# A change to a kernel

A Trainium2 kernel in raw Bass. Each change is traced through the code before it is run; then its result is given, and at the end why.

## The inputs

The reference program's inputs, by name, type and shape:

~~~text
x: float32 [8, 112, 512]
ctx_1024: float32 [8, 375, 256]
L0_attn_wq: float32 [512, 512]
L0_attn_wk: float32 [512, 512]
L0_attn_wv: float32 [512, 512]
L0_attn_wo: float32 [512, 512]
L0_xattn_Wq: float32 [512, 2048]
L0_xattn_Wk: float32 [256, 2048]
L0_xattn_Wv: float32 [256, 2048]
L0_xattn_Wo: float32 [2048, 512]
L0_xattn_gq: float32 [128]
L0_xattn_gk: float32 [128]
L0_ffn_gate_w: float32 [8, 512]
L0_ffn_gate_bias: float32 [8]
L0_ffn_shared_gw: float32 [1408, 512]
L0_ffn_shared_dw: float32 [512, 704]
L0_ffn_up_w: float32 [8, 704, 512]
L0_ffn_down_w: float32 [8, 512, 352]
~~~

## The kernel

This version passes the check below. Parts that the changes do not touch are left out, as marked.

~~~python
from contextlib import ExitStack
import concourse.bass as bass
from concourse import mybir
F32 = mybir.dt.float32
F32R = mybir.dt.float32r
U32 = mybir.dt.uint32
ALU = mybir.AluOpType
ACT = mybir.ActivationFunctionType
AX_X = mybir.AxisListType.X
P = 128
BANK = 512
B, T, D = 8, 112, 512
TOK = B * T
DC = D // P
HALF = B // 2
HT = HALF * T
# ... lines 17 to 19 left out
SA_HEADS, SA_DH, WINDOW = 16, 32, 64
# ... lines 21 to 23 left out
XA_HEADS, XA_DH = 16, 128
KV, CD = 375, 256
CC = CD // P
KT_N = 3
KT = KV // KT_N
KVP = KV + 1
PAIRS = XA_HEADS // 2
PW = 2 * XA_DH
# ... lines 32 to 45 stand in the diff
    eng.wait_ge(sem, i * per + n)
def run_slots(eng, slot, head, lag, groups):
# ... lines 48 to 55 left out
def round_high(pool, hi, raw, zero):
    zeros = zero[0:raw.shape[0], 0:1]
    if len(raw.shape) == 3:
        zeros = zeros.unsqueeze(2)
    return pool.tensor_tensor(hi, raw, zeros.broadcast_to(list(raw.shape)), ALU.add)
def three_products(pe, out, st_hi, st_lo, mv_hi, mv_lo, first, last):
    pe.matmul(out, st_hi, mv_hi, start=first, stop=False)
    pe.matmul(out, st_lo, mv_hi, start=False, stop=False)
    return pe.matmul(out, st_hi, mv_lo, start=False, stop=last)
def layer_norm_stages(env, sem, x, rows, tiles, groups=1):
    st, mv, rstd, half = env["ln_stats"], env["ln_mv"], env["ln_rstd"], env["neg_half"]
    ends = [tiles * (g + 1) // groups for g in range(groups)]
    def stat(dve, t):
        dve.bn_stats(st[0:rows, t, :], x[0:rows, t, :]).then_inc(sem["ln_stat"], 1)
        dve.wait_ge(sem["ln_stat"], t + 1)
        dve.bn_aggr(mv[0:rows, t, :], st[0:rows, t, :]).then_inc(sem["ln_mean"], 1)
    def power(pool, g):
# ... lines 73 to 75 left out
        pool.tensor_scalar(part, mv[0:rows, start:end, 1], LN_EPS, None, ALU.add).then_inc(sem["ln_eps"], 1)
        pool.wait_ge(sem["ln_eps"], g + 1)
        pool.tensor_tensor(part, part, half[0:rows, start:end], ALU.pow).then_inc(sem["ln_pow"], 1)
# ... lines 79 to 83 left out
def turn_stages(nc, env, sem, norm_done, banks):
    resid, hi, lo, ident = env["resid"], env["xT_hi"], env["xT_lo"], env["ident"]
    n = len(banks)
    views = [bank[:, 0:DC * P].rearrange("p (c t) -> p c t", c=DC) for bank in banks]
# ... lines 88 to 94 left out
    def high(act, t):
        act.wait_ge(sem["turned"], t + 1)
        act.copy(hi[:, :, t * P:(t + 1) * P], views[t % n]).then_inc(sem["turn_hi"], 1)
    def low(dve, t):
# ... lines 99 to 109 left out
def land_views(nc):
    def views(user, wanted):
        with ExitStack() as es:
            return {n: es.enter_context(nc.sbuf_tensor(f"{user}_{n}", [P] + shape, dt))[:] for n, shape, dt in wanted}
    v = views("land_xa", [("ctx", [B, 2 * CC, KV], F32R), ("wk_raw", [CC, PW], F32),
                          ("wk_hi", [CC, PW], F32R), ("wk_lo", [CC, PW], F32R), ("wq_raw", [DC, PW], F32),
                          ("wq_hi", [DC, PW], F32R), ("wq_lo", [DC, PW], F32R)])
# ... lines 117 to 124 stand in the diff
    wanted = [("qT_hi", [2, TOK], F32R), ("qT_lo", [2, TOK], F32R), ("q_sq", [2, HT], F32), ("k_sq", [KT_N * PW], F32),
              ("k_hat", [KT_N * PW], F32), ("kT_place", [2 * 2 * KVP], F32), ("nat_raw", [2, KT_N * CD], F32)]
    with ExitStack() as es:
        v = {n: es.enter_context(nc.sbuf_tensor("front_" + n, [P] + shape, dt))[:] for n, shape, dt in wanted}
        for n, shape in (("front_banks", [2, BANK]), ("k01_ps", [BANK])):
            v[n] = es.enter_context(nc.psum_tensor("front_" + n, [P] + shape, F32))[:]
        return v
def expert_views(nc):
    F, E, NB = F32, EXPERTS, SLOT_TILES
    pad = 2 * 2 * TOK + 2 * HT + 2 * 2 * KVP + 2 * KT_N * PW - 2 * HC * TOK - 4 * HT
    front = [("h_hi", [HC, TOK], F32R), ("h_lo", [HC, TOK], F32R), ("silu_g", [2, HT], F), ("h_full", [2, HT], F), ("pad", [pad], F),
# ... lines 136 to 138 left out
    blocks = [("x_nat", [2, D], F), ("xb_hi", [D], F32R), ("xb_lo", [D], F32R),
# ... lines 140 to 143 left out
              ("ends", [E], F), ("starts", [E], F), ("passed", [NB, E], F), ("owner_f", [NB], F), ("owner", [NB], U32),
              ("slots_f", [2 * TILES], F), ("slots", [2 * TILES], U32)]
# ... lines 146 to 152 stand in the diff
                v.setdefault(n, es.enter_context(nc.psum_tensor(f"ex_{raw}_{n}", [P] + shape, F32))[:])
    v["logitsT"] = v["logitsT"][0:2 * E]
    v["gate_hi"], v["gate_lo"] = v["gate_hl"][:, :, 0], v["gate_hl"][:, :, 1]
    return v
def self_attention(nc, env, xT, x, ctxT, wvT, w_quads, w_pairs, ctx_nat, gains):
    N = QUADS * B
    LOWEST = -3.0e38
    resid, xT_hi, xT_lo, ident = env["resid"], env["xT_hi"], env["xT_lo"], env["ident"]
    ctx, wv_hi, wv_lo = env["ctx"], env["wv_hi"], env["wv_lo"]
    SPAN = HALF + 1
    with ExitStack() as es:
        def sb(name, shape, dt=F32):
# ... lines 165 to 171 left out
        xT_raw = sb("xT_raw", [P, DC, TOK])
# ... lines 173 to 182 left out
        y_ps = ps("y_ps", [P, BANK])
        proj_ps = ps("proj_ps", [P, BANK])
        names = """x_loaded ctx_loaded wo_loaded xT_hi_done xT_lo_done wv_hi_done wv_lo_done consts_set ctx_hi_done ctx_lo_done
            wo_hi_done wo_lo_done v_ready v_copied proj_ready proj_copied scores_ready max_ready shifted_done
# ... lines 187 to 193 stand in the diff
        turn, turn_high, turn_low = turn_stages(nc, env, sem, sem["ln_done"], [proj_ps])
        block = es.enter_context(nc.Block())
        k_view = scores_ps[0:KT, 1:1 + KT_N, 0:PW]
        q_view = [scores_ps[:, 0, 0:HT], probsT_ps[:, 0:HT]]
# ... lines 198 to 203 left out
        PROJ_SLOTS = {0: (4, 7), 1: (7, 10), 2: (10, 15), 3: (15, 16)}
        ctx_slots = {7: 0, 11: 1, 15: 2, 19: 3, 27: 4, 29: 5}
        wo_slots = {3: 0, 4: 1, 5: 2, 6: 3}
        def wait(eng, name, n):
            if n > 0:
                eng.wait_ge(sem[name], n)
# ... lines 210 to 215 left out
        def copies_in(s):
            first, last = PROJ_SLOTS.get(s - 1, (0, 0))
            late = [last - 1] if last > first else []
            first, last = PROJ_SLOTS.get(s, (0, 0))
# ... lines 220 to 222 left out
        def places(buf, q, b):
# ... lines 224 to 226 left out
            at = b % HALF
# ... lines 228 to 231 left out
        def tile_cols(t):
            at = t * P - (HALF * T if t >= HALF else 0)
# ... lines 234 to 244 left out
        def ctx_part(k):
            half, b = divmod(k, HALF)
            return ctx_raw[:, :, b * KV:(b + 1) * KV], half
        @block.sync
        def _(sp):
            def load_w(w, q):
                wait(sp, w + "_lo_done", q - 1)
                sp.dma_start(w_raw[:, q % 2, WHICH[w], :], w_quads[q, :, WHICH[w], :]).then_inc(sem[f"{w}_{q % 2}_loaded"], 16)
# ... lines 253 to 259 stand in the diff
            load_w("wk", 1)
# ... lines 261 to 265 left out
            sp.dma_start(wo_raw, w_quads[:, :, 2, :].rearrange("q p n -> p q n")).then_inc(sem["wo_loaded"], 16)
            sp.dma_start(resid[:], x).then_inc(sem["x_loaded"], 16)
            sp.wait_ge(sem["xT_lo_done"], 2 * DC)
            sp.dma_start(ctx_raw, ctxT[:, :, 0:HALF * KV]).then_inc(sem["ctx_loaded"], 16)
            sp.wait_ge(sem["wo_lo_done"], QUADS)
            sp.dma_start(env["wk_raw"].rearrange("p a n -> p (a n)"), w_pairs[0, :, 4 * PW:6 * PW]).then_inc(first["wk_loaded"], 16)
            sp.dma_start(env["wq_raw"].rearrange("p a n -> p (a n)"), w_pairs[0, :, 0:4 * PW]).then_inc(first["wq_loaded"], 16)
            sp.dma_start(env["gain_in"][:], gains).then_inc(first["gains_loaded"], 16)
            sp.wait_ge(sem["ctx_lo_done"], HALF)
            sp.dma_start(ctx_raw, ctxT[:, :, HALF * KV:B * KV]).then_inc(sem["ctx_loaded"], 16)
            sp.wait_ge(sem["exp_done"], N)
            sp.dma_start(env["nat_raw"][0:KT, 0], ctx_nat[0, :, 0, :]).then_inc(first["nat_raw_0_loaded"], 16)
        @block.gpsimd
        def _(pool):
            pool.memset(ident[:], 0.0).then_inc(sem["consts_set"], 1)
            pool.memset(mask[:], 0.0).then_inc(sem["consts_set"], 1)
            pool.memset(env["neg_half"][:], -0.5).then_inc(sem["consts_set"], 1)
            pool.memset(env["ones"][:], 1.0).then_inc(sem["consts_set"], 1)
            pool.memset(env["zero"][:], 0.0).then_inc(sem["consts_set"], 1)
            pool.memset(env["sum_eps"][:], XA_DH * RMS_EPS).then_inc(sem["consts_set"], 1)
            pool.wait_ge(sem["consts_set"], 6)
            pool.affine_select(out=ident[:], in_=ident[:], compare_op=ALU.not_equal, fill=1.0, base=0,
                               pattern=[[-1, P]], channel_multiplier=1).then_inc(sem["consts_set"], 1)
            pool.affine_select(out=mask[0:T], in_=mask[0:T], compare_op=ALU.is_ge, fill=MASKED, base=WINDOW // 2,
                               pattern=[[0, QUAD], [-1, T]], channel_multiplier=1).then_inc(sem["consts_set"], 1)
            def power(t):
# ... lines 292 to 295 left out
                pool.tensor_tensor(part, part, half[:, t:t + 1], ALU.pow).then_inc(sem["ln_pow"], 1)
# ... lines 297 to 336 left out
            for k in (6, 7):
                part, _ = ctx_part(k)
# ... lines 339 to 342 left out
        def _(act):
            def split_hi(w, q):
                wait(act, f"{w}_{q % 2}_loaded", 16 * (q // 2 + 1))
                if q >= 2:
                    wait(act, "proj_ready", all_proj(q - 2))
                act.copy(qk_hi[:, q % 2, WHICH[w], :], w_raw[:, q % 2, WHICH[w], :]).then_inc(sem[w + "_hi_done"], 1)
            def copy_projection(n):
# ... lines 350 to 352 left out
                act.copy((qT, kT)[k][:, q, g * HT:(g + 1) * HT], src).then_inc(sem["proj_copied"], 1)
            def copy_values(b):
                wait(act, "v_ready", b + 1)
                wait(act, "o_ready", QUADS * (b - 2))
                act.copy(V[0:T, b % 3, :], proj_ps[0:T, :]).then_inc(sem["v_copied"], 1)
# ... lines 358 to 366 stand in the diff
                act.copy(wv_hi[:, c, :], wv_raw[:, c, :]).then_inc(sem["wv_hi_done"], 1)
# ... lines 368 to 378 left out
            def outputs_high(u):
                b, q = divmod(u, QUADS)
                wait(act, "o_ready", u + 1)
                if b >= HALF:
                    wait(act, "y_ready", QUADS * (b - 3) + q - 3)
                act.copy(places(oT_hi, q, b), o_copies(u)).then_inc(sem["oT_hi_done"], 1)
            def copy_probsT(u):
                wait(act, "probsT_ready", u + 1)
                wait(act, "o_ready", u - 1)
                act.copy(probsT[0:T, u % 2, :], probsT_ps[0:T, 0:QUAD * T]).then_inc(sem["probsT_copied"], 1)
            def context_high(k):
# ... lines 390 to 393 left out
                act.copy(ctx[:, k, 0:CC, :], part).then_inc(sem["ctx_hi_done"], 1)
            def queries_out(h):
                act.wait_ge(first["q_ready"], h + 1)
                act.activation(qT_hi[:, h, 0:HT], q_view[h], ACT.Copy, scale=env["gain"][:, 0:1]).then_inc(first["q_hi_done"], 1)
# ... lines 398 to 447 left out
        def _(dve):
# ... lines 449 to 494 left out
            def context_low(k):
                part, _ = ctx_part(k)
# ... lines 497 to 562 left out
        def _(pe):
# ... lines 564 to 576 left out
            def values(b, chunks):
# ... lines 578 to 581 left out
                cols = slice(b * T, (b + 1) * T)
                for c in chunks:
                    wait(pe, "wv_lo_done", c + 1)
                    mm = three_products(pe, proj_ps[0:T, :], xT_hi[:, c, cols], xT_lo[:, c, cols],
# ... lines 586 to 591 stand in the diff
                for n in range(4):
                    wait(pe, "xT_lo_done", 2 * c + PROJ[n][1] + 1)
                    mm = project(scores_ps[:, n], n, c, c == 0, c == DC - 1)
# ... lines 595 to 601 stand in the diff
                wait(pe, "max_ready", QUAD * u)
                cols = slice(b * T, (b + 1) * T)
                for r in range(QUAD):
                    rows = slice(r * SA_DH, (r + 1) * SA_DH)
                    mm = pe.matmul(scores_ps[0:T, r, 0:T], qT[rows, q, cols], kT[rows, q, cols], start=True, stop=True)
# ... lines 607 to 623 left out
            def output_product(u):
# ... lines 625 to 631 left out
                three_products(pe, y_ps[:], oT_hi[:, q, tile_cols(t)], oT_lo[:, q, tile_cols(t)], wo_part(qk_hi, q),
                               wo_part(qk_lo, q), q == 0, q == QUADS - 1).then_inc(sem["y_ready"], 1)
# ... lines 634 to 692 left out
            for t in range(2):
                cols = slice(t * KT, (t + 1) * KT)
                for c in range(CC):
                    mm = three_products(pe, env["k01_ps"][0:KT, t * PW:(t + 1) * PW], ctx[:, 1, c, cols], ctx[:, 1, CC + c, cols],
# ... lines 697 to 707 stand in the diff
    ctx = env["ctx"]
    norm, ahead = env["cross_norm"], env["ex_first"]
    ln_stat, ln_power, ln_apply = layer_norm_stages(env, norm, resid, P, TILES, groups=TILES)
    with ExitStack() as es:
        def sb(name, shape, dt=F32):
            return es.enter_context(nc.sbuf_tensor("xa_" + name, shape, dt))
        def ps(name, shape):
            return es.enter_context(nc.psum_tensor("xa_" + name, shape, F32))
        v = expert_views(nc)
# ... lines 717 to 726 stand in the diff
        top_w, total, mix, over, run = v["top_w"], v["total"], v["mix"], v["over"], v["run"]
        n_tiles, ends, starts, passed = v["n_tiles"], v["ends"], v["starts"], v["passed"]
        owner_f, owner, slots_f, slots = v["owner_f"], v["owner"], v["slots_f"], v["slots"]
        gu_ps, et_ps, ey_ps = v["gu_ps"], v["et_ps"], v["ey_ps"]
        sb("front", [P, FRONT])
# ... lines 732 to 755 left out
        y_ps = ps("y_ps", [P, BANK])
# ... lines 757 to 761 left out
        sem = {n: es.enter_context(nc.semaphore("xa_" + n)) for n in names}
        sem.update(env["xa_first"])
# ... lines 764 to 768 left out
        names_x += [f"x_{k}_loaded" for k in range(2)] + [f"y_{k}_stored" for k in range(2)]
        names_x += [f"scattered_{t}" for t in range(TILES)]
        names_x += [f"got_{k}" for k in range(2 * TILES)]
        xs = {n: es.enter_context(nc.semaphore("ex_" + n)) for n in names_x + LN_SEMS}
        xs.update(env["ex_first"])
# ... lines 774 to 779 stand in the diff
            return 0 if u == 0 else TILES + u - 1
        SPARE = (LAST_U - 2) % RING
        def got_at(n):
            return got[:, n, :] if n < 6 else raw[SPARE][:, (n - 6) * D:(n - 5) * D]
# ... lines 784 to 787 left out
        def split_hi(pool, i, q, name, raw, hi, done, per, count):
            hold(pool, sem[name + "_loaded"], i, 16, 16 * (q + 1))
            hold(pool, sem[done], i, per, count)
            round_high(pool, hi[:], raw[:], env["zero"]).then_inc(sem[name + "_hi_done"], 1)
        def split_lo(dve, i, q, name, raw, hi, lo):
            hold(dve, sem[name + "_hi_done"], i, 1, q + 1)
            dve.tensor_tensor(lo[:], raw[:], hi[:].bitcast(F32), ALU.subtract).then_inc(sem[name + "_lo_done"], 1)
# ... lines 795 to 815 left out
        def joined_cols(j):
            at = j % HALF * 2 * T
# ... lines 818 to 827 left out
        def _(sp):
# ... lines 829 to 840 left out
            def load_weights(q, name):
                raw, cols = {name: (raw, cols) for raw, name, cols in loads}[name]
                if not isinstance(q, int) or q > 0:
                    sp.wait_ge(sem[name + "_lo_done"], q)
                sp.dma_start(raw[:, :, :].rearrange("p a n -> p (a n)"), w_pairs[q, :, cols]).then_inc(sem[name + "_loaded"], 16)
# ... lines 846 to 864 left out
            sp.dma_start(gate_w, gateT).then_inc(xs["gate_loaded"], 16)
            sp.dma_start(gate_b, gate_bias.partition_broadcast(P)).then_inc(xs["gate_loaded"], 16)
            sp.wait_ge(sem["nat_1_stored"], 16 * HALF)
            load_nat(1, 0, B + 1)
            sp.wait_ge(xs["consts_set"], 1)
# ... lines 870 to 882 left out
            sp.dma_start(raw[0][:, UP], w_units[UNIT_A, :, UP]).then_inc(xs["up_0_loaded"], 16)
            load_nat(2, 0, N - B + 2)
            sp.wait_ge(sem["k_ready"], 2 * (N - B + 3))
            sp.dma_start(raw[0][:, DOWN], w_units[UNIT_A, :, DOWN]).then_inc(xs["down_0_loaded"], 16)
            for u in range(N - B + 3, N):
                load_nat(u % B, 0, u)
            def load_up(u, unit):
                if u == RING:
                    sp.wait_ge(xs["up_lo_v"], 2)
# ... lines 892 to 908 stand in the diff
                    sp.wait_ge(xs["xb_turned"], j - 1)
                sp.dma_start(x_nat[:, j % 2, :], sorted_x[j * P:(j + 1) * P, :]).then_inc(xs[f"x_{j % 2}_loaded"], 16)
            def store_y(j):
                sp.wait_ge(xs["y_taken"], TILES + j + 1)
                sp.dma_start(sorted_y[j * P:(j + 1) * P, :], y_sb[:, j % 2, :]).then_inc(xs[f"y_{j % 2}_stored"], 16)
            for u in (1, 2):
                unit = unit_of(u)
# ... lines 916 to 939 left out
        def _(pool):
# ... lines 941 to 971 left out
            def slot(s, i):
# ... lines 973 to 1001 left out
                if s == B + 2:
                    pool.memset(y_sb[:, 0, :], 0.0).then_inc(xs["consts_set"], 1)
# ... lines 1004 to 1014 left out
            query_scale(0, 0, HALF)
# ... lines 1016 to 1024 stand in the diff
                ln_apply(pool, t)
# ... lines 1026 to 1034 left out
            pool.memset(h_blk[:, HID:HPAD], 0.0).then_inc(xs["consts_set"], 1)
# ... lines 1036 to 1038 left out
            for t in range(TILES):
                for k in range(2):
                    at = k * TILES + t
# ... lines 1042 to 1047 left out
            for n in range(GATHERS):
                t, k = divmod(n, 2)
                at = k * TILES + t
                pool.indirect_dma_start(got_at(n), None, sorted_y,
                                        bass.IndirectOffsetOnAxis(ap=slots[:, at:at + 1], axis=0)).then_inc(xs[f"got_{n}"], 16)
# ... lines 1053 to 1055 left out
        def _(act):
            def queries_out(i, p):
# ... lines 1058 to 1061 left out
                act.activation(q_sq[:, h, :], y_ps[:, 0:HT], ACT.Square).then_inc(sem["q_sq_done"], 1)
            def slot(s, i):
# ... lines 1064 to 1083 left out
                if 0 <= u < B:
                    act.wait_ge(sem[f"nat_raw_{u % 2}_loaded"], 16 * (u // 2 + 1))
# ... lines 1086 to 1088 left out
                    act.copy(nat[0:KT, u % 2, 0], nat_raw[0:KT, u % 2]).then_inc(sem["nat_hi_done"], 1)
                u = s - 2
                if 0 <= u < N:
                    hold(act, sem["probsT_ready"], i, B, u + 1)
                    hold(act, sem["c_ready"], i, B, u)
                    act.copy(probsT_hi[0:KT], turn_ps[0:KT, :, 0:KT_N * T]).then_inc(sem["probsT_hi_done"], 1)
# ... lines 1095 to 1104 left out
                if j is not None:
                    hold(act, sem["o_ready"], i, HALF, j + 1)
                    hold(act, sem["y_ready"], i, TILES, TILES * (j // HALF - 1) + min(2 * (j % HALF) + 2, TILES))
                    act.copy(oT_hi[:, :, joined_cols(j)], o_view).then_inc(sem["oT_hi_done"], 1)
# ... lines 1109 to 1111 left out
                if s in (N - 4, N - 3):
                    act.wait_ge(xs["up_0_loaded"], 16)
                    act.wait_ge(sem["k_ready"], 2 * s)
                    for c in (0, 1) if s == N - 4 else (2, 3):
                        act.copy(up_hi[:, c, :], raw[0][:, c * CHUNK:(c + 1) * CHUNK]).then_inc(xs["up_hi_done"], 1)
            act.wait_ge(sem["gain_ready"], 1)
            run_slots(act, slot, HEAD, 0, PAIRS)
            def up_high(u):
# ... lines 1120 to 1144 stand in the diff
                    act.wait_ge(xs["up_ready"], UPS + j)
                act.copy(xb_hi[:], et_ps[:, 0, :]).then_inc(xs["xb_hi_done"], 1)
            def context_high(u):
# ... lines 1148 to 1150 left out
                act.copy(cT_hi[:, :, :, u % 2 * T:(u % 2 + 1) * T], c_view).then_inc(sem["cT_hi_done"], 1)
            def probs_high(u):
                act.wait_ge(sem["probsT_ready"], u + 1)
                act.wait_ge(sem["c_ready"], u)
                act.copy(probsT_hi[0:KT], turn_ps[0:KT, :, 0:KT_N * T]).then_inc(sem["probsT_hi_done"], 1)
            def output_high(j, view):
                act.wait_ge(sem["o_ready"], j + 1)
                act.copy(oT_hi[:, :, joined_cols(j)], view).then_inc(sem["oT_hi_done"], 1)
# ... lines 1159 to 1161 left out
            act.copy(kT_hi[:, :, 0:KV], turn_ps[:, :, 0:KV]).then_inc(sem["kT_hi_done"], 1)
# ... lines 1163 to 1175 left out
            act.wait_ge(sem["y_ready"], TILES * (PAIRS - 1) + TILES - 2)
# ... lines 1177 to 1211 left out
        def _(dve):
# ... lines 1213 to 1219 left out
            def square_sum(i, s, second):
# ... lines 1221 to 1223 left out
                at = KT_N * T if second else KVP
# ... lines 1225 to 1248 left out
                    hold(dve, sem["y_ready"], i, TILES, tiles_by(u))
# ... lines 1250 to 1311 left out
            first_square_sums()
# ... lines 1313 to 1321 stand in the diff
                if j >= 1:
                    dve.wait_ge(xs["up_ready"], UPS + j)
# ... lines 1324 to 1330 stand in the diff
                count[0] += 1
# ... lines 1332 to 1374 left out
            def weigh():
# ... lines 1376 to 1380 left out
                step(dve.reciprocal(total[:, 1, :], total[:, 0, :]))
# ... lines 1382 to 1401 stand in the diff
                dve.wait_ge(xs["y_ready"], n + 1)
                if base == 0:
                    dve.wait_ge(xs[f"scattered_{t}"], 32)
                if base > 0:
                    dve.wait_ge(xs["combined"], 2 * t + 2)
                dve.tensor_tensor(resid[:, t, :], resid[:, t, :], ey_ps[:, n % 2, :], ALU.add).then_inc(xs["y_taken"], 1)
            def take(j):
                n = TILES + j
                dve.wait_ge(xs["y_ready"], n + 1)
# ... lines 1411 to 1414 left out
                dve.tensor_copy(y_sb[:, j % 2, :], ey_ps[:, n % 2, :]).then_inc(xs["y_taken"], 1)
# ... lines 1416 to 1436 left out
            def add(t, bank):
                dve.wait_ge(sem["y_ready"], TILES * (PAIRS - 1) + t + 1)
# ... lines 1439 to 1527 left out
        def _(pe):
# ... lines 1529 to 1544 left out
            def turn_squares(i, s, second):
# ... lines 1546 to 1548 left out
                at, b = KT_N * T if second else KVP, m % 2 * 2 + second
# ... lines 1550 to 1591 left out
            def slot(s, i):
# ... lines 1593 to 1599 left out
                if 0 <= u < N:
# ... lines 1601 to 1604 left out
                    for h in range(2):
                        for t in range(KT_N):
                            at = (2 * t + h) * XA_DH
# ... lines 1608 to 1620 left out
                        mm.then_inc(sem["y_ready"], 1)
# ... lines 1622 to 1688 left out
            def places():
# ... lines 1690 to 1695 left out
                              picked[:, t, :].unsqueeze(1).broadcast_to([P, later, E]), start=False, stop=(t == TILES - 2))
                pe.matmul(et_ps[:, 1, 0:TILES * E], every[:], picked[:].rearrange("p t e -> p (t e)"), start=True,
# ... lines 1698 to 1712 stand in the diff
                mm.then_inc(xs["up_ready"], 1)
            def dense_down(unit, t, base):
                n = base + t
                if t == 0:
                    pe.wait_ge(xs["down_lo_done"], unit + 1)
                    pe.wait_ge(xs["h_lo_done"], unit * UPS + HC)
                if t == HT // P:
                    pe.wait_ge(xs["h_lo_done"], unit * UPS + UPS)
# ... lines 1721 to 1730 stand in the diff
                if j >= 1:
                    pe.wait_ge(xs["xb_lo_done"], j)
                for c in range(DC):
                    mm = pe.transpose(et_ps[:, 0, c * P:(c + 1) * P], x_nat[:, j % 2, c * P:(c + 1) * P], ident[:])
                mm.then_inc(xs["xb_turned"], 1)
            def block_up(j):
# ... lines 1737 to 1741 left out
                for d in range(DC):
                    x_hi, x_lo = xb_hi[:, d * P:(d + 1) * P], xb_lo[:, d * P:(d + 1) * P]
                    for half in range(2):
                        w = slice(half * HID, (half + 1) * HID)
                        w_lo = slice(d * CHUNK + half * HID, d * CHUNK + (half + 1) * HID)
# ... lines 1747 to 1756 left out
            def block_down(j):
                u, n = j + 1, TILES + j
                pe.wait_ge(xs["hT_done"], j + 1)
                pe.wait_ge(xs[f"down_{u % RING}_loaded"], 16 * (u // RING + 1))
# ... lines 1761 to 1765 left out
                mm.then_inc(xs["y_ready"], 1)
# ... lines 1767 to 1771 left out
                mm.then_inc(sem["y_ready"], 1)
# ... lines 1773 to 1784 left out
            for h in range(2):
                for t in range(KT_N):
                    at = (2 * t + h) * XA_DH
# ... lines 1788 to 1842 left out
            pe.wait_ge(xs["consts_set"], 2)
            for j in range(NB):
# ... lines 1845 to 1848 left out
                    dense_down(0, TILES - 1, 0)
# ... lines 1850 to 1857 stand in the diff
            block_down(NB - 1)
            for k in range(1, UPS):
# ... lines 1860 to 1866 stand in the diff
    with ExitStack() as es:
        def sb(name, shape, dt=F32):
            return es.enter_context(nc.sbuf_tensor(name, shape, dt))
        env = {
            "resid": sb("resid", [P, TILES, D]),
            "xT_hi": sb("xT_hi", [P, DC, TOK], F32R),
            "xT_lo": sb("xT_lo", [P, DC, TOK], F32R),
            "ident": sb("ident", [P, P]),
            "neg_half": sb("neg_half", [P, 8]),
            "ones": sb("ones", [P, 2]),
            "zero": sb("zero", [P, 1]),
            "ln_stats": sb("ln_stats", [P, B, 6]),
            "ln_mv": sb("ln_mv", [P, B, 2]),
            "ln_rstd": sb("ln_rstd", [P, B]),
        }
        env["gain_in"], env["gain"] = sb("gain_in", [P, 2]), sb("gain", [P, 1])
        env.update(land_views(nc))
        sb("land", [P, LAND_XA])
        for n in ("k_ss", "k_ms", "k_inv", "sum_eps"):
            env[n] = sb(n, [P, 2 * KT_N])
        env.update(front_views(nc))
# ... lines 1888 to 1894 stand in the diff
    from concourse.bass_utils import run_bass_kernel_spmd
    a = {k: np.asarray(v) for k, v in inputs.items()}
    def chunks(w):
        return w.reshape(w.shape[0] // P, P, w.shape[1]).transpose(1, 0, 2)
# ... lines 1899 to 1901 left out
    for q in range(QUADS):
        rows = slice(q * P, (q + 1) * P)
# ... lines 1904 to 1906 left out
    for q in range(PAIRS):
        cols = slice(q * PW, (q + 1) * PW)
        pairs.append(np.concatenate([chunks(a["L0_xattn_Wq"][:, cols]).reshape(P, -1),
                                     chunks(a["L0_xattn_Wk"][:, cols]).reshape(P, -1),
                                     chunks(a["L0_xattn_Wv"][:, cols]).reshape(P, -1),
                                     chunks(a["L0_xattn_Wo"][cols]).reshape(P, -1)], axis=1))
    shared_gw, shared_dw = a["L0_ffn_shared_gw"], a["L0_ffn_shared_dw"]
    def unit(up, down):
# ... lines 1915 to 1924 stand in the diff
        "ctxT": chunks(ctx.reshape(B * KV, CD).T),
        "ctx_nat": ctx.reshape(B // 2, 2, KT_N, KT, CD).transpose(0, 3, 1, 2, 4).reshape(B // 2, KT, 2, KT_N * CD),
        "wvT": chunks(a["L0_attn_wv"].T),
        "w_quads": np.stack(quads),
        "w_pairs": np.stack(pairs),
        "gains": np.stack([a["L0_xattn_gq"], a["L0_xattn_gk"]], axis=1),
# ... lines 1931 to 1936 stand in the diff
    aps = [nc.dram_tensor(k, v.shape, mybir.dt.from_np(v.dtype), kind="ExternalInput").ap() for k, v in arrays.items()]
    out = nc.dram_tensor("out", (B, T, D), F32, kind="ExternalOutput").ap()
    decoder_layer(nc, *aps, out)
    r = run_bass_kernel_spmd(nc, [arrays], core_ids=[0])
    return r.results[0]["out"]
~~~

## The check

Each version is built for the chip and then run in the instruction-level simulator with its race detector on. The run must end, and the outputs must be finite and agree with the reference within bounds. A version can fail by a data race, a semaphore race, a deadlock, NaN or inf, wrong values, a read of memory that it has not written, or a refusal by the build. The simulator fills memory that was never written with NaN and refuses most reads of bytes that still belong to an earlier tile.

## Change 1, to the kernel above

~~~diff
--- before.py
+++ after.py
@@ -32,14 +32,17 @@
 XA_SCALE = float(XA_DH) ** -0.5
 EXPERTS, HID, SHARED = 8, 352, 704
 UNITS_E = EXPERTS + SHARED // HID
-HID_TILES = [(0, P), (P, P), (2 * P, HID - 2 * P)]
-HC = len(HID_TILES)
+HC = -(-HID // P)
 UPS = 2 * HC
 TILES = TOK // P
 UNIT_W = DC * 2 * HID + HC * D
 CHUNK = 2 * HID
 SLOT_TILES = 2 * TOK // P + EXPERTS - 1
 HPAD = HC * P
+WIDE = 2 * HPAD
+WIDE_W = DC * WIDE + HC * D
+HALF_P = P // 2
+FIRST_HID = SHARED - HPAD
 def hold(eng, sem, i, per, n):
     if isinstance(i, int) and i * per + n <= 0:
         return
@@ -117,8 +120,9 @@
     v.update(views("land_sa", [("pad", [LAND_CTX], F32), ("w_raw", [2, 2, D], F32), ("wv_raw", [DC, D], F32)]))
     v.update(views("land_wv", [("half", [LAND_CTX // 2], F32), ("wv_hi", [DC, D], F32R), ("wv_lo", [DC, D], F32R)]))
     v.update(views("land_low", [("low_0", [UNIT_W], F32R)]))
-    v.update(views("land_ex", [("raw_0", [UNIT_W], F32), ("up_hi", [DC, CHUNK], F32R), ("up_lo", [DC, CHUNK], F32R),
+    v.update(views("land_ex", [("raw_0", [UNIT_W], F32), ("up_wide", [DC, WIDE], F32R), ("up_lo", [DC, CHUNK], F32R),
                                ("down_hi", [HC * D], F32R), ("down_lo", [HC * D], F32R), ("got", [6, D], F32)]))
+    v["up_hi"] = v["up_wide"][:, :, 0:CHUNK]
     return v
 FRONT = 2 * 2 * TOK + 2 * HT + 2 * KT_N * PW
 def front_views(nc):
@@ -146,7 +150,7 @@
     v = {}
     for raw, dt in (("raw", F32), ("low", F32R)):
         with ExitStack() as es:
-            for n, shape, kind in front + [(raw, [2, UNIT_W], dt)] + blocks:
+            for n, shape, kind in front + [(raw, [2, WIDE_W], dt)] + blocks:
                 part = es.enter_context(nc.sbuf_tensor(f"ex_{raw}_{n}", [P] + shape, kind))[:]
                 v.setdefault(n, part)
             for n, shape in (("gu_ps", [2, 2, BANK]), ("et_ps", [2, BANK]), ("ey_ps", [2, BANK])):
@@ -187,7 +191,7 @@
             sum_ready exp_done inv_ready probs_done probsT_ready probsT_copied o_ready oT_hi_done oT_lo_done y_ready
             y_added""".split() + LN_SEMS + TURN_SEMS
         names += [f"{w}_{what}" for w in ("wq", "wk") for what in ("0_loaded", "1_loaded", "hi_done", "lo_done")]
-        names += [f"{array}_{c}_loaded" for array in ("wv", "xT") for c in range(DC)]
+        names += [f"wv_{c}_loaded" for c in range(DC)] + [f"xT_{c}_{g}_loaded" for c in range(DC) for g in range(2)]
         sem = {n: es.enter_context(nc.semaphore("sa_" + n)) for n in names}
         first = env["xa_first"]
         st, mv, rstd, half = env["ln_stats"], env["ln_mv"], env["ln_rstd"], env["neg_half"]
@@ -253,7 +257,9 @@
             load_w("wq", 0)
             load_w("wk", 0)
             for c in range(DC):
-                sp.dma_start(xT_raw[:, c, :], xT[:, c, :]).then_inc(sem[f"xT_{c}_loaded"], 16)
+                for g in range(2):
+                    cols = slice(g * HT, (g + 1) * HT)
+                    sp.dma_start(xT_raw[:, c, cols], xT[:, c, cols]).then_inc(sem[f"xT_{c}_{g}_loaded"], 16)
             for c in range(DC):
                 sp.dma_start(wv_raw[:, c, :], wvT[:, c, :]).then_inc(sem[f"wv_{c}_loaded"], 16)
             load_w("wq", 1)
@@ -358,9 +364,9 @@
             split_hi("wq", 0)
             split_hi("wk", 0)
             for c in range(DC):
-                wait(act, f"xT_{c}_loaded", 16)
                 for g in range(2):
                     cols = slice(g * HT, (g + 1) * HT)
+                    wait(act, f"xT_{c}_{g}_loaded", 16)
                     act.copy(xT_hi[:, c, cols], xT_raw[:, c, cols]).then_inc(sem["xT_hi_done"], 1)
             for c in range(DC):
                 wait(act, f"wv_{c}_loaded", 16)
@@ -586,6 +592,9 @@
                                         wv_hi[:, c, :], wv_lo[:, c, :], c == 0, c == DC - 1)
                 if c == DC - 1:
                     mm.then_inc(sem["v_ready"], 1)
+            wait(pe, "consts_set", 8)
+            for _ in range(11):
+                pe.matmul(y_ps[:, 0:P], ident[:], ident[:], start=True, stop=True)
             wait(pe, "wq_lo_done", 1)
             wait(pe, "wk_lo_done", 1)
             for c in range(DC):
@@ -595,7 +604,6 @@
                     if c == DC - 1:
                         mm.then_inc(sem["proj_ready"], 1)
             values(0, range(DC))
-            wait(pe, "consts_set", 8)
             def scores(u):
                 b, q = divmod(u, QUADS)
                 wait(pe, "proj_copied", max(4, proj_done(q, b // HALF)))
@@ -697,11 +705,11 @@
                                         env["wk_hi"][:, c, :], env["wk_lo"][:, c, :], c == 0, c == CC - 1)
             mm.then_inc(first["k_ready"], 1)
     return sorted(handle.num for handle in sem.values())
-def cross_and_experts(nc, env, w_pairs, ctx_nat, ctx_split, gateT, gate_bias, w_units, sorted_x, sorted_y, out, ended):
+def cross_and_experts(nc, env, w_pairs, ctx_nat, ctx_split, gateT, gate_bias, w_units, w_last, sorted_x, sorted_y, out, ended):
     LAG, HEAD = 5, B + 4
     N = PAIRS * B
     E, NB = EXPERTS, SLOT_TILES
-    UNIT_A, UNIT_B = EXPERTS, EXPERTS + 1
+    UNIT_A = EXPERTS
     LAST_U = NB + 1
     RING = 3
     resid, xT_hi, xT_lo, ident = env["resid"], env["xT_hi"], env["xT_lo"], env["ident"]
@@ -717,10 +725,11 @@
         h_hi, h_lo, silu_g, h_full, y_sb = v["h_hi"], v["h_lo"], v["silu_g"], v["h_full"], v["y_sb"]
         gate_w, gate_b, gate_hi, gate_lo, gate_hl = (v[n] for n in "gate_w gate_b gate_hi gate_lo gate_hl".split())
         before, every, iota_e, level, upto, iota_j = (v[n] for n in "before every iota_e level upto iota_j".split())
+        assert LAST_U % 2 == 0 and LAST_U % RING == 1
         raw = [env["raw_0"], v["raw"][:, 0], v["raw"][:, 1]]
         low = [env["low_0"], v["low"][:, 0], v["low"][:, 1]]
         up_hi, up_lo, down_hi, down_lo, got = (env[n] for n in "up_hi up_lo down_hi down_lo got".split())
-        high = [up_hi, up_lo]
+        high, up_wide = [up_hi, up_lo], env["up_wide"]
         x_nat, xb_hi, xb_lo, h_blk, hT, logitsT = v["x_nat"], v["xb_hi"], v["xb_lo"], v["h_blk"], v["hT"], v["logitsT"]
         score, chosen, onehot, weighed = v["score"], v["chosen"], v["onehot"], v["weighed"]
         picked, slot_of, top_v, top_i, top_f = v["picked"], v["slot_of"], v["top_v"], v["top_i"], v["top_f"]
@@ -774,6 +783,14 @@
         out_stat, out_power, out_apply = layer_norm_stages(env, xs, resid, P, TILES, groups=TILES)
         GATHERS = 2 * TILES
         UP, DOWN = slice(0, DC * CHUNK), slice(DC * CHUNK, UNIT_W)
+        UP_LAST, DOWN_LAST = slice(0, DC * WIDE), slice(DC * WIDE, WIDE_W)
+        def rows_of(unit, c):
+            return slice(HALF_P, P) if (unit, c) == (0, HC - 1) else slice(0, P)
+        def up_cols(u, c):
+            n = WIDE if u == LAST_U else CHUNK
+            return slice(c * n, (c + 1) * n)
+        def high_of(u, c):
+            return up_wide[:, c, :] if u == LAST_U else high[u % 2][:, c, :]
         def ups_before(u):
             return 0 if u == 0 else min(UPS + u - 1, UPS + NB)
         def downs_before(u):
@@ -892,17 +909,24 @@
                     sp.wait_ge(xs["up_lo_g"], 2)
                 if u > RING:
                     sp.wait_ge(xs["up_ready"], ups_before(u - RING + 1))
-                sp.dma_start(raw[u % RING][:, UP], w_units[unit, :, UP]).then_inc(xs[f"up_{u % RING}_loaded"], 16)
+                if u == LAST_U:
+                    sp.wait_ge(xs["y_ready"], downs_before(u - RING + 1))
+                    sp.dma_start(raw[u % RING][:, UP_LAST], w_last[:, UP_LAST]).then_inc(xs[f"up_{u % RING}_loaded"], 16)
+                else:
+                    sp.dma_start(raw[u % RING][:, UP], w_units[unit, :, UP]).then_inc(xs[f"up_{u % RING}_loaded"], 16)
             def load_down(u, unit):
                 if u == RING:
                     sp.wait_ge(xs["down_lo_done"], 1)
                 if u > RING:
                     sp.wait_ge(xs["y_ready"], downs_before(u - RING + 1))
-                sp.dma_start(raw[u % RING][:, DOWN], w_units[unit, :, DOWN]).then_inc(xs[f"down_{u % RING}_loaded"], 16)
+                if u == LAST_U:
+                    sp.dma_start(raw[u % RING][:, DOWN_LAST], w_last[:, DOWN_LAST]).then_inc(xs[f"down_{u % RING}_loaded"], 16)
+                else:
+                    sp.dma_start(raw[u % RING][:, DOWN], w_units[unit, :, DOWN]).then_inc(xs[f"down_{u % RING}_loaded"], 16)
             sp.wait_ge(xs["owner_ready"], 1)
             def unit_of(u):
                 if u == LAST_U:
-                    return UNIT_B
+                    return None
                 return sp.value_load(owner[0:1, u - 1:u], min_val=0, max_val=EXPERTS - 1)
             def load_x(j):
                 if j >= 2:
@@ -1016,9 +1040,9 @@
             run_slots(pool, slot, HEAD, 0, PAIRS)
             def up_low(u):
                 for c in (2, 3):
-                    cols = slice(c * CHUNK, (c + 1) * CHUNK)
+                    cols = up_cols(u, c)
                     pool.wait_ge(xs["up_hi_done"], DC * u + c + 1)
-                    pool.tensor_tensor(low[u % RING][:, cols], raw[u % RING][:, cols], high[u % 2][:, c, :].bitcast(F32),
+                    pool.tensor_tensor(low[u % RING][:, cols], raw[u % RING][:, cols], high_of(u, c).bitcast(F32),
                                        ALU.subtract).then_inc(xs["up_lo_g"], 1)
             def normalise(t):
                 ln_power(pool, t)
@@ -1120,25 +1144,25 @@
                 act.wait_ge(xs[f"up_{u % RING}_loaded"], 16 * (u // RING + 1))
                 act.wait_ge(xs["up_ready"], ups_before(max(u - 1, 1)))
                 for c in range(DC):
-                    act.copy(high[u % 2][:, c, :], raw[u % RING][:, c * CHUNK:(c + 1) * CHUNK]).then_inc(xs["up_hi_done"], 1)
+                    act.copy(high_of(u, c), raw[u % RING][:, up_cols(u, c)]).then_inc(xs["up_hi_done"], 1)
             def down_high(unit, u):
                 act.wait_ge(xs[f"down_{u % RING}_loaded"], 16 * (u // RING + 1))
                 if unit == 1:
                     act.wait_ge(xs["y_ready"], TILES)
-                act.copy(down_hi, raw[u % RING][:, DOWN]).then_inc(xs["down_hi_done"], 1)
+                act.copy(down_hi, raw[u % RING][:, DOWN_LAST if u == LAST_U else DOWN]).then_inc(xs["down_hi_done"], 1)
             def silu(k, base):
-                m = HID_TILES[k % HC][1]
+                rows = rows_of(min(base, 1), k % HC)
                 act.wait_ge(xs["up_ready"], base + k + 1)
                 if base + k >= 2:
                     act.wait_ge(xs["mul_done"], base + k - 1)
-                act.activation(silu_g[0:m, (base + k) % 2, :], gu_ps[0:m, (base + k) % 2, 0, 0:HT], ACT.Silu).then_inc(xs["silu_done"], 1)
+                act.activation(silu_g[rows, (base + k) % 2, :], gu_ps[0:P - rows.start, (base + k) % 2, 0, 0:HT], ACT.Silu).then_inc(xs["silu_done"], 1)
             def hidden_high(unit, k):
                 g, c = divmod(k, HC)
-                m = HID_TILES[c][1]
+                rows = rows_of(unit, c)
                 act.wait_ge(xs["mul_done"], k + 1 if unit == 0 else UPS + NB + k + 1)
                 if unit == 1 and k == 0:
                     act.wait_ge(xs["y_ready"], TILES)
-                act.copy(h_hi[0:m, c, g * HT:(g + 1) * HT], h_full[0:m, k % 2, :]).then_inc(xs["h_hi_done"], 1)
+                act.copy(h_hi[rows, c, g * HT:(g + 1) * HT], h_full[rows, k % 2, :]).then_inc(xs["h_hi_done"], 1)
             def block_x(j):
                 act.wait_ge(xs["xb_turned"], j + 1)
                 if j >= 1:
@@ -1313,9 +1337,9 @@
             run_slots(dve, slot, HEAD, 0, PAIRS)
             def up_low(u, *chunks):
                 for c in chunks or (0, 1):
-                    cols = slice(c * CHUNK, (c + 1) * CHUNK)
+                    cols = up_cols(u, c)
                     dve.wait_ge(xs["up_hi_done"], DC * u + c + 1)
-                    dve.tensor_tensor(low[u % RING][:, cols], raw[u % RING][:, cols], high[u % 2][:, c, :].bitcast(F32),
+                    dve.tensor_tensor(low[u % RING][:, cols], raw[u % RING][:, cols], high_of(u, c).bitcast(F32),
                                       ALU.subtract).then_inc(xs["up_lo_v"], 1)
             def block_low(j):
                 dve.wait_ge(xs["xb_hi_done"], j + 1)
@@ -1324,7 +1348,7 @@
                 dve.tensor_tensor(xb_lo[:], et_ps[:, 0, :], xb_hi[:].bitcast(F32), ALU.subtract).then_inc(xs["xb_lo_done"], 1)
             def down_low(unit, u):
                 dve.wait_ge(xs["down_hi_done"], unit + 1)
-                dve.tensor_tensor(down_lo, raw[u % RING][:, DOWN], down_hi.bitcast(F32),
+                dve.tensor_tensor(down_lo, raw[u % RING][:, DOWN_LAST if u == LAST_U else DOWN], down_hi.bitcast(F32),
                                   ALU.subtract).then_inc(xs["down_lo_done"], 1)
             count = [0]
             def step(ins):
@@ -1382,20 +1406,19 @@
                 for k in range(2):
                     step(dve.tensor_tensor(mix[:, k, :], top_w[:, k, :], total[:, 1, :], ALU.mult))
             def gated(k, base):
-                m = HID_TILES[k % HC][1]
+                rows = rows_of(min(base, 1), k % HC)
                 n = base + k
                 dve.wait_ge(xs["silu_done"], n + 1)
                 shared = k if base == 0 else UPS + k
                 if shared >= 2:
                     dve.wait_ge(xs["h_lo_done"], shared - 1)
-                dve.tensor_tensor(h_full[0:m, k % 2, :], silu_g[0:m, n % 2, :], gu_ps[0:m, n % 2, 1, 0:HT],
+                dve.tensor_tensor(h_full[rows, k % 2, :], silu_g[rows, n % 2, :], gu_ps[rows, n % 2, int(rows.start == 0), 0:HT],
                                   ALU.mult).then_inc(xs["mul_done"], 1)
             def hidden_low(unit, k):
                 g, c = divmod(k, HC)
-                m = HID_TILES[c][1]
-                cols = slice(g * HT, (g + 1) * HT)
+                rows, cols = rows_of(unit, c), slice(g * HT, (g + 1) * HT)
                 dve.wait_ge(xs["h_hi_done"], unit * UPS + k + 1)
-                dve.tensor_tensor(h_lo[0:m, c, cols], h_full[0:m, k % 2, :], h_hi[0:m, c, cols].bitcast(F32),
+                dve.tensor_tensor(h_lo[rows, c, cols], h_full[rows, k % 2, :], h_hi[rows, c, cols].bitcast(F32),
                                   ALU.subtract).then_inc(xs["h_lo_done"], 1)
             def add_shared(t, base):
                 n = base + t
@@ -1698,15 +1721,14 @@
                           stop=True).then_inc(xs["places_ready"], 1)
             def dense_up(k, base, w_hi, w_lo, between=None):
                 g, c = divmod(k, HC)
-                at, m = HID_TILES[c]
                 n = base + k
                 if n >= 2:
                     pe.wait_ge(xs["mul_done"], n - 1)
                 cols = slice(g * HT, (g + 1) * HT)
-                for half in range(2):
-                    w = slice(half * HID + at, half * HID + at + m)
+                for half in range(1 if (base, c) == (0, HC - 1) else 2):
+                    w = slice((2 * c + half) * P, (2 * c + half + 1) * P)
                     for d in range(DC):
-                        mm = three_products(pe, gu_ps[0:m, n % 2, half, 0:HT], w_hi[:, d, w], w_lo[:, d, w],
+                        mm = three_products(pe, gu_ps[:, n % 2, half, 0:HT], w_hi[:, d, w], w_lo[:, d, w],
                                             xT_hi[:, d, cols], xT_lo[:, d, cols], d == 0, d == DC - 1)
                         if between is not None and (half, d) == (1, 1):
                             between()
@@ -1721,10 +1743,10 @@
                 if n >= 2:
                     pe.wait_ge(xs["y_taken"], n - 1)
                 cols = slice(t * P, (t + 1) * P)
-                for c, (_, m) in enumerate(HID_TILES):
-                    w = slice(c * D, (c + 1) * D)
-                    mm = three_products(pe, ey_ps[:, n % 2, :], h_hi[0:m, c, cols], h_lo[0:m, c, cols],
-                                        down_hi[0:m, w], down_lo[0:m, w], c == 0, c == HC - 1)
+                for c in range(HC):
+                    w, rows = slice(c * D, (c + 1) * D), rows_of(unit, c)
+                    mm = three_products(pe, ey_ps[:, n % 2, :], h_hi[rows, c, cols], h_lo[rows, c, cols],
+                                        down_hi[rows, w], down_lo[rows, w], c == 0, c == HC - 1)
                 mm.then_inc(xs["y_ready"], 1)
             def turn_block(j):
                 pe.wait_ge(xs[f"x_{j % 2}_loaded"], 16 * (j // 2 + 1))
@@ -1850,8 +1872,8 @@
                 else:
                     block_down(j - 1)
                 turn_hidden(j)
-            last_hi = high[LAST_U % 2]
-            last_lo = low[LAST_U % RING][:, UP].rearrange("p (a n) -> p a n", a=DC)
+            last_hi = up_wide
+            last_lo = low[LAST_U % RING][:, UP_LAST].rearrange("p (a n) -> p a n", a=DC)
             pe.wait_ge(xs["up_lo_v"], 2 * (LAST_U + 1))
             pe.wait_ge(xs["up_lo_g"], 2 * (LAST_U + 1))
             dense_up(0, UPS + NB, last_hi, last_lo)
@@ -1860,7 +1882,7 @@
                 dense_up(k, UPS + NB, last_hi, last_lo)
             for t in range(TILES):
                 dense_down(1, t, TILES + NB)
-def decoder_layer(nc, xT, x, ctxT, ctx_nat, wvT, w_quads, w_pairs, gains, gateT, gate_bias, w_units, out):
+def decoder_layer(nc, xT, x, ctxT, ctx_nat, wvT, w_quads, w_pairs, gains, gateT, gate_bias, w_units, w_last, out):
     sorted_x = nc.dram_tensor("sorted_x", (SLOT_TILES * P, D), F32, kind="Internal").ap()
     sorted_y = nc.dram_tensor("sorted_y", (SLOT_TILES * P, D), F32, kind="Internal").ap()
     ctx_split = nc.dram_tensor("ctx_split", (B // 2, KT, 2, 2, KT_N * CD), F32, kind="Internal").ap()
@@ -1888,7 +1910,7 @@
         for group, wanted in (("cross_norm", LN_SEMS + TURN_SEMS), ("xa_first", XA_FIRST_SEMS), ("ex_first", EX_FIRST_SEMS)):
             env[group] = {n: es.enter_context(nc.semaphore(f"{group}_{n}")) for n in wanted}
         ended = self_attention(nc, env, xT, x, ctxT, wvT, w_quads, w_pairs, ctx_nat, gains)
-        cross_and_experts(nc, env, w_pairs, ctx_nat, ctx_split, gateT, gate_bias, w_units, sorted_x, sorted_y, out, ended)
+        cross_and_experts(nc, env, w_pairs, ctx_nat, ctx_split, gateT, gate_bias, w_units, w_last, sorted_x, sorted_y, out, ended)
 def kernel(**inputs):
     import numpy as np
     import concourse.bacc as bacc
@@ -1915,10 +1937,15 @@
         tail = np.zeros((HC * P - HID, D), down.dtype)
         return np.concatenate([chunks(up).reshape(P, -1), chunks(np.concatenate([down, tail], axis=0)).reshape(P, -1)], axis=1)
     units = [unit(a["L0_ffn_up_w"][e].T, a["L0_ffn_down_w"][e].T) for e in range(EXPERTS)]
-    for s in range(SHARED // HID):
-        rows = slice(s * HID, (s + 1) * HID)
-        gu = np.concatenate([shared_gw[SHARED:][rows], shared_gw[:SHARED][rows]], axis=0)
-        units.append(unit(gu.T, shared_dw.T[rows]))
+    gate_up = np.stack([shared_gw[SHARED:].T, shared_gw[:SHARED].T], axis=1)
+    def interleaved(rows):
+        return np.concatenate([gate_up[:, :, c:min(c + P, rows.stop)].reshape(D, -1) for c in range(rows.start, rows.stop, P)], axis=1)
+    whole, half = FIRST_HID // P * P, FIRST_HID % P
+    up = np.concatenate([interleaved(slice(0, FIRST_HID)), np.zeros((D, CHUNK - 2 * FIRST_HID), shared_gw.dtype)], axis=1)
+    down = np.concatenate([shared_dw.T[:whole], np.zeros((P - half, D), shared_dw.dtype), shared_dw.T[whole:FIRST_HID]], axis=0)
+    units.append(np.concatenate([chunks(up).reshape(P, -1), chunks(down).reshape(P, -1)], axis=1))
+    last = np.concatenate([chunks(interleaved(slice(FIRST_HID, SHARED))).reshape(P, -1),
+                           chunks(shared_dw.T[FIRST_HID:]).reshape(P, -1)], axis=1)
     arrays = {
         "xT": chunks(x.reshape(TOK, D).T),
         "x_rows": x.reshape(TILES, P, D).transpose(1, 0, 2),
@@ -1931,6 +1958,7 @@
         "gateT": chunks(a["L0_ffn_gate_w"].T),
         "gate_bias": a["L0_ffn_gate_bias"],
         "w_units": np.stack(units),
+        "w_last": last,
     }
     arrays = {"in_" + k: np.ascontiguousarray(v) for k, v in arrays.items()}
     nc = bacc.Bacc("TRN2", target_bir_lowering=False, num_devices=1)
~~~

### Trace

1. Diff in order.
 - Constants: `HID_TILES` is removed. HC=3, HPAD=384, WIDE=768, WIDE_W=4·768+1536=4608, HALF_P=64, FIRST_HID=320. CHUNK=704, UNIT_W=4352.
 - `land_ex`: `up_wide` [4,768] replaces `up_hi` [4,704], which becomes a slice of it.
 - `expert_views`: the raw/low pair widens from 4352 to 4608 words each.
 - xT loads split into 8 halves with 8 semaphores.
 - PE: 11 identity matmuls into `y_ps`, and the `consts_set` wait moves earlier.
 - `w_last`, `UP_LAST`, `DOWN_LAST`, `rows_of`, `up_cols`, `high_of` are new, and `load_up` gains a `y_ready` wait.
 - `silu`, `hidden_high`, `gated`, `hidden_low`, `dense_up`, `dense_down` get new partition ranges.
 - Host packing: shared units of 320 and 384 hidden columns.

2. Land overlay. land_xa holds ctx 8·4·375=12000 words, wk 3·512, wq 3·1024: 16608. New land_ex is 4352+3072+2816+1536+1536+3072=16384, formerly 16128, so it remains below the 16608 words of land_xa.

3. Do the shifted pieces reach ctx batches still being read? ctx is 1500 words per batch. `up_hi` chunks now start at 4352, 5120, 5888, 6656. At s=N-4 ACT writes chunks 0 and 1, ending at 5824, which lies in b=2 and 3. It waits `sem["k_ready"], 2 * s`, which covers units up to N-5, hence b=3. At s=N-3 chunks 2 and 3 span 5888..7360, in b=3 and 4; 2(N-3) covers b=4, whose bytes end at 7500. Closed by that wait with the new numbers.

4. The other pieces: `up_lo` 7424..10240 touches b=4..6, as 7168..9984 did. `down_hi` 10240..11776 touches b=6,7, as before. `down_lo` 11776..13312 touches b=7, wk_raw, wk_hi, wk_lo, the same set as 11520..13056. `got` 13312..16384 touches wk_lo and the three wq buffers, as 13056..16128 did. No new victim appears.

5. The expert overlay: `raw` grows by 512 words, moving raw[2] by 1 KiB and the blocks by 2 KiB. The xa tensors under them are in left-out lines, so neither the total nor every new neighbour can be formed. Blocks move upward, away from the front.

6. xT halves: `xT_raw[:, c, cols]` takes HT=448 columns and signals `xT_{c}_{g}_loaded`; ACT waits `wait(act, f"xT_{c}_{g}_loaded", 16)` before copying exactly those columns. One DMA per semaphore. The Trainium skill says only the full 16 means the data has landed, and 16 is waited for. The low pass on DVE is left out; its input still follows `xT_hi_done`.

7. Warm-up: the pool raises `consts_set` six times, waits for 6, then issues two selects, giving 8. Nothing there depends on PE. `ident` is complete at 8. `y_ps[:, 0:P]` is one bank, 512 B of columns, with start and stop on each matmul. The output products on `y_ps` have `q == 0` as start, from the same PE queue, where matmuls complete in order. Readers wait `y_ready` or `proj_ready`, neither of which the warm-up raises. No reader meets the identity data.

8. Unit A packing. `interleaved(slice(0,320))`: 256 columns (gate 128, up 128), 256 more, then gate 64 and up 64: 640, padded to 704. `dense_up` uses `(2 * c + half) * P`: c=0 takes 0:256, c=1 256:512, c=2 only half 0, 512:640. For c=2 the output bank has gate on partitions 0..63 and up on 64..127, in bank half 0.

9. Unit A consumers at c=2: rows=64:128. `silu` reads `gu_ps[0:P - rows.start...]`=0:64 and writes `silu_g[64:128]`: 64 lanes each, start addresses separate. `gated` reads silu_g[64:128] and gu_ps[64:128, n%2, 0], since `int(rows.start == 0)` is 0. Both inputs start in quadrant 2; one is in PSUM. ACT and DVE in one bank are ordered by `silu_done`. PE's next use of that bank waits `mul_done`.

10. `dense_down(0)`: c=2 uses partitions 64:128 of h and down. Host down has 256 rows, 64 zeros, then 64 rows, so the last 64 sit on partitions 64..127 of chunk 2. Could the 64-row matmul collide with the full-row one in bank `ey_ps[:, n%2]`? The skill warns about different row tiles writing one bank at once. The neighbours use all 128 rows, so they share row group 64..127 and cannot be side by side; the three c=2 products share one row tile.

11. `between` is called only at (half,d)==(1,1). For base 0, c=2 there is no half 1, so a callback passed at k=2 or 5 would be lost. The calling lines are left out; the printed last-unit calls pass none.

12. Last unit, u=22: 22%3=1 and 22%2=0, as the new assert demands. raw[1] is 4608 wide. `interleaved(320..704)` gives 768 columns; three down chunks of full rows. `rows_of(1, c)` is always 0:128. `min(base,1)` gives 1 for base UPS+NB=27. Copies fill 768 columns of `up_wide`, and low is formed in place over matching `up_cols`. Nothing unwritten is multiplied.

13. Reuse: `up_high(22)` waits `ups_before(21)`=26, so u=20's block_up has finished reading up_hi. u=21 uses up_lo at 7424, clear of up_wide's end. `UP_LAST` 0:3072 overruns the old DOWN start 2816 of u=19 in raw[1]; the added wait `downs_before(u - RING + 1)`, with argument 20, covers block 18's down product. `DOWN_LAST` has the same wait.

14. Can the added wait stall SP for ever? It needs block_down(18), which PE issues after block_up(19): x 19 and unit 20 must be loaded. Unit 20 is two loads ahead. `load_x(19)` needs only turned blocks up to 17; its place relative to `load_up(22)` is in left-out lines. `load_down(22)` has always needed the same count, so a `load_x(19)` standing between the two would close a cycle. No printed line does that.

15. `unit_of(22)` returns None, and `load_up`/`load_down` take the `w_last` branch without using it. `w_units` has 9 entries and UNIT_A=8. The argument order of `decoder_layer` ends `w_units, w_last`, matching the dict order.

16. `got_at` uses raw[2], 8·512=4096 of 4608. `h_hi` rows 0..63 of chunk 2 are first written for unit 1 and read only there. `hidden_high` at k=0 waits `y_ready` TILES before overwriting.

17. Weighing: no printed line shows a fault. Open places are the hidden SP order (step 14), the hidden `between` callers (step 11) and the shifted blocks (step 5). The riskiest new access is the wider UP_LAST load over unit 19's down weights, closed by `sp.wait_ge(xs["y_ready"], downs_before(u - RING + 1))`. The forecast is a pass, with a hang as the main alternative.

Verdict before the run: it passes the check (chance of passing: 70 in 100).

### Result

The version passed the check.

## Why change 1 passed

A near version failed with a data race:

~~~text
RaceCondition: Single-core race (core 0)
WRITE(ex_raw_raw) without proper synchronization with prior op WRITE(ex_raw_raw) that updates ex_down_1_loaded to 112, but this WRITE only waited on ex_down_1_loaded >= 96 since its last clear or decrement (16 increments before that are not counted). Both are SDMA packets (numbered per (queue, engine) ring, over the whole run, in the order their producers registered them): prior is packets on HWDGE queue of SP (qSPDynamicHW) engines 0,1,2,3,4,5,6,7,8,9,10,11,12,13,14,15 (#213 on engine 0); current is packets on HWDGE queue of SP (qSPDynamicHW) engines 0,1,2,3,4,5,6,7,8,9,10,11,12,13,14,15 (#21 [cut]
[cut]
~~~

From that version to this one:

~~~diff
--- before.py
+++ after.py
@@ -911,4 +911,5 @@
                     sp.wait_ge(xs["up_ready"], ups_before(u - RING + 1))
                 if u == LAST_U:
+                    sp.wait_ge(xs["y_ready"], downs_before(u - RING + 1))
                     sp.dma_start(raw[u % RING][:, UP_LAST], w_last[:, UP_LAST]).then_inc(xs[f"up_{u % RING}_loaded"], 16)
                 else:
~~~

The riskiest place is the last unit's load into `raw[1]` (22 % 3 = 1). `UP_LAST` spans words 0 to 3072, while unit 19's down weights lie in the same slot from 2816 to 4352, so 256 words overlap. The old up wait, `ups_before(20)` = 25, covers block_up(18) only. The added `sp.wait_ge(xs["y_ready"], downs_before(u - RING + 1))` waits for 7 + 19 = 26. That is block_down(18), which itself waits for `down_1_loaded` at 16 · 7 = 112, so unit 19's load has landed and been used.

The near version lacks only this line. Its message names a prior write to `ex_raw_raw` that raises `ex_down_1_loaded` to 112, with only 96 (unit 16) waited for. The prior is unit 19's down load. The current write is likely the `UP_LAST` load, since its semaphore is cut from the message. Both are on the SP queue. The Trainium skill's DMA page states that one queue does not order two DMAs and that the completion semaphore does; the message applies that rule. Harm on a chip is not run.

The trace in hindsight. The forecast was right. Step 13 decided it: 3072 against 2816, and argument 20 giving `y_ready` 26 for block 18. The near run confirms that the overlap is real and that this line closes it. Steps 5, 11 and 14 rested on left-out lines: the buffers beneath the moved blocks, the callers that pass `between`, and the place of `load_x(19)` in SP's order. The pass settles all three for the simulator: no refusal, no harmful loss of a callback, no hang. Step 6 did not see the DVE low pass. Step 10's reasoning on row groups stays not run on a chip.

To carry over. When one load into a ring slot is made wider than the earlier ones, compare its new end with the start of the slot's other region. Check that its wait covers the last load and use of that region too, even when both loads share a queue.
